# A change to a kernel

A Trainium2 kernel in raw Bass. Each change is traced through the code before it is run; then its result is given, and at the end why.

## The inputs

The reference program's inputs, by name, type and shape:

~~~text
x: float32 [64, 128, 256]
ctx_1024: float32 [64, 128, 256]
g_xattn: float32 [2]
g_ffn: float32 [2]
L0_ffn_w1: float32 [1024, 256]
L0_ffn_conv_w: float32 [1024, 1, 3]
L0_ffn_conv_b: float32 [1024]
L0_ffn_w2: float32 [256, 1024]
L1_xattn_Wq: float32 [256, 256]
L1_xattn_Wk: float32 [256, 256]
L1_xattn_Wv: float32 [256, 256]
L1_ffn_gate_weight: float32 [8, 256]
L1_ffn_e_score_correction_bias: float32 [8]
L1_ffn_gate_proj: float32 [8, 128, 256]
L1_ffn_up_proj: float32 [8, 128, 256]
L1_ffn_down_proj: float32 [8, 256, 128]
~~~

## The kernel

This version passes the check below. Parts that the changes do not touch are left out, as marked.

~~~python
from contextlib import ExitStack
import concourse.bass as bass
from concourse import mybir
F32 = mybir.dt.float32
F16 = mybir.dt.float16
ALU = mybir.AluOpType
ACT = mybir.ActivationFunctionType
AX = mybir.AxisListType
P = 128
TILES = 64
D = 256
DC = D // P
HEADS = 16
DH = D // HEADS
SLOT = 4 * DH
VW = 2 * DH
HG = 4
NG = HEADS // HG
PAIRS = HEADS // 2
UNROLL = 8
HID = 1024
HC = HID // P
GT = 4
GROUPS = TILES // GT
GW = GT * P
EXPERTS = 8
EGROUPS = 4
TOP = 2
WS = 32.0
# ... lines 30 to 32 left out
def reach(engine, semaphore, value):
    if isinstance(value, int) and value <= 0:
        return
    engine.wait_ge(semaphore, value)
# ... lines 37 to 44 left out
def head_of(g, k):
    return 8 * (g // 2) + 2 * k + g % 2, g % 2
def inside(t, count):
    return not isinstance(t, int) or 0 <= t < count
class Shared:
    pass
def load_stage(nc, io, m, sem):
# ... lines 52 to 60 left out
    with nc.Block() as block:
        @block.sync
        def _(sp):
            for c in range(chunks):
                sp.dma_start(m.x[:, c * per:(c + 1) * per, :], x_view[:, c * per:(c + 1) * per, :]).then_inc(x_in[c], 16)
            for c in range(chunks):
                sp.dma_start(m.ctx[:, c * per:(c + 1) * per, :], ctx_view[:, c * per:(c + 1) * per, :]).then_inc(ctx_in[c], 16)
            sp.wait_ge(ctx_in[0], 16)
        @block.scalar
        def _(act):
            act.dma_start(m.gates[:, 0:2], io["g_xattn"].rearrange("(a n) -> a n", a=1).broadcast_to([P, 2])).then_inc(gates_in, 16)
            act.dma_start(m.gates[:, 2:4], io["g_ffn"].rearrange("(a n) -> a n", a=1).broadcast_to([P, 2])).then_inc(gates_in, 16)
# ... lines 73 to 76 left out
        def _(pool):
# ... lines 78 to 82 left out
            nc.gpsimd.tensor_copy(m.ident16[:, :], m.ident32[:, :]).then_inc(const_made, 1)
# ... lines 84 to 86 left out
        def _(dve):
            for c in range(chunks):
                dve.wait_ge(x_in[c], 16)
                with dve.Fori(c * per // UNROLL, (c + 1) * per // UNROLL) as j:
                    for u in range(UNROLL):
                        nc.vector.bn_stats(m.stats[:, j * UNROLL + u, :], m.x[:, j * UNROLL + u, :])
def deviation_stage(nc, m, sem, name, start_loads=None):
# ... lines 94 to 97 left out
    with nc.Block() as block:
        if start_loads is not None:
            @block.sync
            def _(sp):
                start_loads(sp)
        @block.vector
        def _(dve):
            even_mean, even_dev, odd_mean, odd_dev = (m.stats[:, :, k] for k in (1, 2, 4, 5))
            nc.vector.tensor_tensor(m.mean2[:, :], even_mean, odd_mean, ALU.add).then_inc(joined, 1)
            nc.vector.tensor_tensor(m.root[:, :], even_mean, odd_mean, ALU.subtract).then_inc(joined, 1)
            nc.vector.tensor_tensor(m.rstd2[:, :], even_dev, odd_dev, ALU.add).then_inc(joined, 1)
            dve.wait_ge(joined, 3)
            nc.vector.tensor_scalar(m.mean2[:, :], m.mean2[:, :], 0.5, None, ALU.mult).then_inc(joined, 1)
            nc.vector.scalar_tensor_tensor(out=m.root[:, :], in0=m.root[:, :], scalar=D / 4.0, in1=m.root[:, :],
                                           op0=ALU.mult, op1=ALU.mult).then_inc(joined, 1)
            dve.wait_ge(joined, 5)
            nc.vector.tensor_tensor(m.rstd2[:, :], m.rstd2[:, :], m.root[:, :], ALU.add).then_inc(joined, 1)
            dve.wait_ge(joined, 6)
            nc.vector.tensor_scalar(m.rstd2[:, :], m.rstd2[:, :], 1.0 / D, LN_EPS, ALU.mult, ALU.add).then_inc(biased, 1)
            dve.wait_ge(rooted, 1)
            nc.vector.reciprocal(m.rstd2[:, :], m.root[:, :]).then_inc(inverted, 1)
            dve.wait_ge(inverted, 1)
        @block.scalar
        def _(act):
            act.wait_ge(biased, 1)
            nc.scalar.activation(m.root[:, :], m.rstd2[:, :], ACT.Sqrt).then_inc(rooted, 1)
def projection_weights(nc, io, m, w_hi, w_lo, psum, make_spread, sem):
    with ExitStack() as ctx:
        raw = ctx.enter_context(nc.sbuf_tensor("proj_raw", [P, 3, DC, D], F32))
        hi = ctx.enter_context(nc.sbuf_tensor("proj_hi", [P, 3, DC, D], F16))
        lo = ctx.enter_context(nc.sbuf_tensor("proj_lo", [P, 3, DC, D], F16))
        loaded, hi_ok, lo_ok, turned, copied = (sem(f"proj_{n}") for n in ("loaded", "hi_ok", "lo_ok", "turned", "copied"))
        def start_loads(sp):
            for n, name in enumerate(("L1_xattn_Wq", "L1_xattn_Wk", "L1_xattn_Wv")):
                sp.dma_start(raw[:, n, :, :], io[name].rearrange("(c p) d -> p c d", p=P)).then_inc(loaded, 16)
        deviation_stage(nc, m, sem, "deviation", start_loads)
        block = ctx.enter_context(nc.Block())
        @block.vector
        def _(dve):
            dve.wait_ge(loaded, 48)
            dve.wait_ge(hi_ok, 1)
            nc.vector.scalar_tensor_tensor(out=lo[:], in0=raw[:], scalar=WS, in1=hi[:], op0=ALU.mult, op1=ALU.subtract).then_inc(lo_ok, 1)
            for n in range(4):
                dve.wait_ge(turned, n + 1)
                dst = (w_hi, w_lo)[n // 2][:, n % 2, :]
                nc.vector.tensor_copy(dst, psum[n % 2][:, 0:6 * P]).then_inc(copied, 1)
            dve.wait_ge(copied, 4)
        @block.scalar
        def _(act):
            act.wait_ge(loaded, 48)
            nc.scalar.activation(hi[:], raw[:], ACT.Copy, scale=WS).then_inc(hi_ok, 1)
        @block.gpsimd
        def _(pool):
            make_spread(pool)
        @block.tensor
        def _(pe):
            for n in range(4):
                pe.wait_ge((hi_ok, lo_ok)[n // 2], 1)
                reach(pe, copied, n - 1)
                src = (hi, lo)[n // 2]
                for k in range(6):
                    last = nc.tensor.transpose(psum[n % 2][:, k * P:(k + 1) * P],
                                               src[:, k // 2, k % 2, (n % 2) * P:(n % 2 + 1) * P], m.ident16[:, :])
                last.then_inc(turned, 1)
def recycle(nc, held):
    nc.clear_and_free_semaphores(held)
    with nc.Block() as block:
        @block.sync
        def _(sp):
            sp.nop()
def attention_stage(nc, io, m, layer, sem_scope):
    L = layer
    scale = WS if layer else 1.0
    TL, SL, EL, VL = (n + L for n in (1, 2, 3, 4))
    FL, last_lag = VL + 1, VL + 2
    head = UNROLL * (-(-last_lag // UNROLL))
    with ExitStack() as ctx:
        held = []
        ctx.callback(recycle, nc, held)
        def sem(name):
            held.append(nc.alloc_semaphore(f"a{layer}_{name}"))
            return held[-1]
        def sb(name, shape, dt):
# ... lines 181 to 187 stand in the diff
            nc.gpsimd.memset(spread[:], scale * scale).then_inc(spread_made, 1)
            pool.wait_ge(spread_made, 1)
            nc.gpsimd.affine_select(out=spread[:], in_=spread[:], pattern=[[-1, PAIRS], [0, P]],
                                    compare_op=ALU.is_equal, fill=0.0, base=0, channel_multiplier=1).then_inc(spread_made, 1)
            pool.wait_ge(spread_made, 2)
            nc.gpsimd.affine_select(out=spread[:], in_=spread[:], pattern=[[-1, PAIRS], [0, P]],
                                    compare_op=ALU.not_equal, fill=scale * scale, base=-SLOT, channel_multiplier=1).then_inc(spread_made, 1)
# ... lines 195 to 205 stand in the diff
        else:
            out_t = bank("out_t")
        KR, VR = 2, (4 if layer else UNROLL)
        q_stack = sb("q_stack", [P, 2, HEADS, 4, DH], F16)
        k_stack = sb("k_stack", [P, KR, HEADS, 4, DH], F16)
        q_turned = sb("q_turned", [P, 4, HEADS // 2, P], F16)
        k_turned = sb("k_turned", [P, 4, HEADS // 2, P], F16)
        normed = sb("normed", [P, 2, D], F32)
        v_pad = sb("v_pad", [P, VR, HEADS, VW], F32)
        exp32 = sb("exp32", [P, 2, NG, HG * P], F32)
        out_t_sb = sb("out_t_sb", [P, NG, P], F32)
        maxes = sb("maxes", [P, HEADS], F32)
        neg_max = sb("neg_max", [P, 2, 2, SLOT], F16)
        neg_max_t = sb("neg_max_t", [P, 2, P], F16)
        rsum = sb("rsum", [P, HEADS], F32)
        mixed = sb("mixed", [P, 2, D], F32)
        gate = sb("gate", [P, 1], F32)
        if layer:
            split = sb("split", [P, 2, 4, D], F16)
            split_t = sb("split_t", [P, 2, 4 * DC, P], F16)
        made, nf_ok, qh_ok, ql_ok, kh_ok, kl_ok = (sem(n) for n in ("made", "nf_ok", "qh_ok", "ql_ok", "kh_ok", "kl_ok"))
        q_turn, k_turn, m_turn = sem("q_turn"), sem("k_turn"), sem("m_turn")
        q_copied, k_copied, m_copied = sem("q_copied"), sem("k_copied"), sem("m_copied")
        scores_ok, max_ok, neg_ok = sem("scores_ok"), sem("max_ok"), sem("neg_ok")
        scores_t_ok, exp_ok, v_ok = sem("scores_t_ok"), sem("exp_ok"), sem("v_ok")
        values_ok, evicted, out_ok, rsum_ok, out_read, fin_ok = (sem(n) for n in (
            "values_ok", "evicted", "out_ok", "rsum_ok", "out_read", "fin_ok"))
        if layer:
            nh_ok, nl_ok, ch_ok, cl_ok = sem("nh_ok"), sem("nl_ok"), sem("ch_ok"), sem("cl_ok")
            s_turn, s_copied, q_proj, kv_proj = sem("s_turn"), sem("s_copied"), sem("q_proj"), sem("kv_proj")
        with nc.Block() as block:
            @block.vector
            def _(dve):
                nc.vector.memset(q_stack[:, :, :, 3, :], 0.0).then_inc(made, 1)
                nc.vector.memset(neg_max[:], 0.0).then_inc(made, 1)
                nc.vector.memset(k_stack[:, :, :, 3, :], 0.0).then_inc(made, 1)
                nc.vector.memset(v_pad[:], 0.0).then_inc(made, 1)
                dve.wait_ge(made, 4)
                nc.vector.memset(k_stack[:, :, :, 3, 0:1], 1.0).then_inc(made, 1)
                nc.vector.memset(v_pad[:, :, :, DH:DH + 1], 1.0).then_inc(made, 1)
                nc.vector.tensor_scalar(gate[:], m.tanh_gates[:, layer:layer + 1], 1.0 / scale, None, ALU.mult).then_inc(made, 1)
                dve.wait_ge(made, 7)
            if not layer:
                @block.gpsimd
                def _(pool):
                    make_spread(pool)
        with nc.Block() as block:
            if layer:
                @block.sync
                def _(sp):
                    sp.wait_ge(cl_ok, 3 * EXPERTS)
                    load_experts(nc, sp, io, m)
# ... lines 258 to 308 stand in the diff
                        reach(pe, out_read, t)
                    for n in range(NG):
                        last = nc.tensor.transpose(out[:, n * P:(n + 1) * P], out_t_sb[:, n, :], m.ident32[:, :])
                    last.then_inc(out_ok, 1)
                def turn_stack(dst, stack, signal):
                    for n in range(PAIRS):
# ... lines 315 to 333 stand in the diff
                                last = nc.tensor.matmul(dst[:, 0:cols], split_t[:, u % 2, (part + source) * DC + c, :],
# ... lines 335 to 384 stand in the diff
                    run_turn, run_scores, run_exps, run_fin = (inside(i - lag, TILES) for lag in (TL, SL, EL, FL))
# ... lines 386 to 392 stand in the diff
                            reach(dve, nl_ok, i - 1)
                        else:
                            reach(dve, qh_ok, i - 1)
# ... lines 396 to 425 stand in the diff
                        nc.vector.tensor_tensor(mixed[:, uF % 2, :].rearrange("p (n r d) -> p r n d", r=2, d=DH),
                                                out[:, :].rearrange("p (r n d) -> p r n d", r=2, d=VW)[:, :, :, 0:DH],
# ... lines 428 to 443 stand in the diff
                        nc.vector.bn_stats(m.stats[:, t, :], m.x[:, t, :])
                run_steps(dve, step, UNROLL, head, TILES, last_lag)
# ... lines 446 to 462 stand in the diff
                            nc.scalar.activation(split[:, u % 2, 1, :], m.ctx[:, i, :], ACT.Copy).then_inc(ch_ok, 1)
                        else:
                            reach(act, k_turn, i - 1)
# ... lines 466 to 494 stand in the diff
                        reach(act, out_ok, t)
                        nc.scalar.activation(out_t_sb[:].rearrange("p n k -> p (n k)"), out_t[:, :], ACT.Copy).then_inc(evicted, 1)
                run_steps(act, step, UNROLL, head, TILES, last_lag)
            @block.gpsimd
            def _(pool):
                def step(i, u):
                    if inside(i, TILES):
                        if layer:
                            reach(pool, ch_ok, i + 1)
                            nc.gpsimd.tensor_tensor(split[:, u % 2, 3, :], m.ctx[:, i, :], split[:, u % 2, 1, :],
                                                    ALU.subtract).then_inc(cl_ok, 1)
                        else:
                            reach(pool, kh_ok, i + 1)
                            nc.gpsimd.tensor_tensor(k_stack[:, u % KR, :, 1, :], heads(m.ctx[:, i, :]), k_stack[:, u % KR, :, 0, :],
                                                    ALU.subtract).then_inc(kl_ok, 1)
                            nc.gpsimd.tensor_tensor(v_pad[:, u % VR, :, 0:DH], heads(m.ctx[:, i, :]),
                                                    gate[:, 0:1, None].broadcast_to([P, HEADS, DH]), ALU.mult).then_inc(v_ok, 1)
                            reach(pool, qh_ok, i + 1)
                            nc.gpsimd.tensor_tensor(q_stack[:, u % 2, :, 2, :], heads(normed[:, u % 2, :]), q_stack[:, u % 2, :, 0, :],
                                                    ALU.subtract).then_inc(ql_ok, 1)
                    if layer and inside(i, TILES):
                        reach(pool, nh_ok, i + 1)
                        nc.gpsimd.tensor_tensor(split[:, u % 2, 2, :], normed[:, u % 2, :], split[:, u % 2, 0, :],
                                                ALU.subtract).then_inc(nl_ok, 1)
                    if inside(i - FL, TILES):
                        t = i - FL
                        reach(pool, out_read, t + 1)
                        nc.gpsimd.tensor_tensor(m.x[:, t, :], m.x[:, t, :], mixed[:, (u - FL) % 2, :], ALU.add).then_inc(fin_ok, 1)
                run_steps(pool, step, UNROLL, head, TILES, last_lag)
def bitnet_stage(nc, io, m):
    lag, head = 3, 4
    with ExitStack() as ctx:
        def sem(name):
            return ctx.enter_context(nc.semaphore(f"b_{name}"))
        def sb(name, shape, dt=F32):
            return ctx.enter_context(nc.sbuf_tensor(f"b_{name}", shape, dt))
        def bank(name, dt=F32):
            return ctx.enter_context(nc.psum_tensor(f"b_{name}", [P, 2048 // (4 if dt == F32 else 2)], dt))
        turn = [bank("turn0", F16), bank("turn1", F16)]
        hid = [bank("hid0"), bank("hid1")]
        out = [bank("out0"), bank("out1")]
        peaks, spread_ps = bank("peaks"), bank("spread_ps")
        w1t = sb("w1t", [P, DC, HID], F16)
        w2t = sb("w2t", [P, HC, D], F16)
        taps = sb("taps", [P, HC, 3])
        conv_b = sb("conv_b", [P, HC])
        weight_mean = sb("weight_mean", [P, 2])
        in_back = sb("in_back", [P, 1])
        out_back = sb("out_back", [P, 1])
        with ExitStack() as prep:
            raw = [prep.enter_context(nc.sbuf_tensor(f"b_raw{n}", [P, 2048], F32)) for n in range(2)]
            scaled = [prep.enter_context(nc.sbuf_tensor(f"b_scaled{n}", [P, 2048], F32)) for n in range(2)]
            tern = [prep.enter_context(nc.sbuf_tensor(f"b_tern{n}", [P, 2048], F16)) for n in range(2)]
            rows = prep.enter_context(nc.sbuf_tensor("b_rows", [P, 2], F32))
            inverse = prep.enter_context(nc.sbuf_tensor("b_inverse", [P, 2], F32))
            w_in, taps_in, rows_ok, total_ok, chain, turned, copied, w1_in = (sem(n) for n in (
                "w_in", "taps_in", "rows_ok", "total_ok", "chain", "turned", "copied", "w1_in"))
            def start_loads(sp):
                sp.dma_start(raw[0][:].rearrange("p (c d) -> p c d", c=HC), io["L0_ffn_w1"].rearrange("(c p) d -> p c d", p=P)).then_inc(w1_in, 16)
                sp.dma_start(raw[1][:].rearrange("p (c d) -> p c d", c=DC), io["L0_ffn_w2"].rearrange("(c p) d -> p c d", p=P)).then_inc(w_in, 16)
                with nc.allow_non_contiguous_dma(reason="small"):
                    sp.dma_start(taps[:], io["L0_ffn_conv_w"].rearrange("(c p) a k -> p c (a k)", p=P)).then_inc(taps_in, 16)
                    sp.dma_start(conv_b[:], io["L0_ffn_conv_b"].rearrange("(c p) -> p c", p=P)).then_inc(taps_in, 16)
            deviation_stage(nc, m, sem, "deviation", start_loads)
            block = prep.enter_context(nc.Block())
            @block.tensor
            def _(pe):
# ... lines 562 to 564 left out
                for n in range(4):
                    reach(pe, copied, n - 1)
                    for k in range(8):
                        q = (n % 2) * 8 + k
                        a, b = (q % HC, q // HC) if n < 2 else (q % DC, q // DC)
                        width = D if n < 2 else HID
                        last = nc.tensor.transpose(turn[n % 2][:, k * P:(k + 1) * P],
                                                   tern[n // 2][:, a * width + b * P:a * width + (b + 1) * P], m.ident16[:, :])
                    last.then_inc(turned, 1)
            @block.vector
            def _(dve):
# ... lines 576 to 597 left out
                for n in range(4):
                    dve.wait_ge(turned, n + 1)
                    dst = w1t[:, n % 2, :] if n < 2 else w2t[:, 4 * (n % 2):4 * (n % 2) + 4, :].rearrange("p c d -> p (c d)")
                    nc.vector.tensor_copy(dst, turn[n % 2][:, :]).then_inc(copied, 1)
                dve.wait_ge(copied, 4)
        normed = sb("normed", [P, GT, D])
# ... lines 604 to 617 left out
        (norm_ok, in_ok, deq_ok, hi_ok, lo_ok, t_turn, t_copied, hid_ok, tap_r, tap_l, conv_ok, hidden_ok,
         peak_ok, peak_turn, mid_ok, diag_ok, spread_ok, mult_ok, ints_ok, out_ok, fin_ok) = (sem(n) for n in (
             "norm_ok", "in_ok", "deq_ok", "hi_ok", "lo_ok", "t_turn", "t_copied", "hid_ok", "tap_r", "tap_l", "conv_ok",
             "hidden_ok", "peak_ok", "peak_turn", "mid_ok", "diag_ok", "spread_ok", "mult_ok", "ints_ok", "out_ok", "fin_ok"))
        with nc.Block() as block:
            @block.tensor
            def _(pe):
# ... lines 625 to 634 left out
                def second_product(t, half):
# ... lines 636 to 643 left out
                    if half == 1:
                        last.then_inc(out_ok, 1)
# ... lines 646 to 674 left out
            def _(dve):
                def convolve(t, u, c):
                    reach(dve, tap_l, t * HC + (c + 1))
                    dst = hidden[:, u % 2, c, :].rearrange("p (t k) -> p t k", k=P)[:, :, 0:P - 1]
                    nc.vector.scalar_tensor_tensor(out=dst, in0=hid[c % 2][:, :].rearrange("p (t k) -> p t k", k=P)[:, :, 1:P],
                                                   scalar=taps[:, c, 2:3], in1=dst, op0=ALU.mult, op1=ALU.add).then_inc(tap_r, 1)
                def largest(t, u, half):
                    last = half == 1
                    reach(dve, hidden_ok, t * HC + (HC if last else HC // 2))
                    dst = peak_half if last else peak_t
# ... lines 685 to 744 left out
                def step(j, u):
                    for c in range(HC + 2):
                        if c < HC and inside(j - 1, GROUPS):
                            convolve(j - 1, u - 1, c)
                        if c == 1 and inside(j - 3, GROUPS):
                            t = j - 3
                            reach(dve, out_ok, t + 1)
                            for k in range(GT):
                                x = m.x[:, t * GT + k, :]
                                last = nc.vector.scalar_tensor_tensor(out=x, in0=out[k // 2][:, (k % 2) * D:(k % 2 + 1) * D],
# ... lines 755 to 777 left out
            def _(act):
                nc.scalar.preload_act_table(ACT.Silu)
                def split(j):
# ... lines 781 to 811 left out
            def _(pool):
                def step(j, u):
                    for c in range(HC):
                        if inside(j - 1, GROUPS):
# ... lines 816 to 818 left out
                            dst = hidden[:, (u - 1) % 2, c, :].rearrange("p (t k) -> p t k", k=P)[:, :, 1:P]
# ... lines 820 to 839 left out
def expert_stage(nc, io, m):
    lag, head = 2, 2
    with ExitStack() as ctx:
        def sem(name):
            return ctx.enter_context(nc.semaphore(f"e_{name}"))
        def sb(name, shape, dt=F32):
            return ctx.enter_context(nc.sbuf_tensor(f"e_{name}", shape, dt))
        def bank(name, dt=F32):
            return ctx.enter_context(nc.psum_tensor(f"e_{name}", [P, 2048 // (4 if dt == F32 else 2)], dt))
        turn = [bank("turn0", F16), bank("turn1", F16)]
        gate_ps, up_ps, weight_ps, route_ps = (bank(n) for n in ("gate_ps", "up_ps", "weight_ps", "route_ps"))
        out = [bank("out0"), bank("out1")]
        wt = {name: sb(f"{name}_t", [P, 2, DC, EXPERTS * P], F16) for name in ("gate", "up")}
# ... lines 853 to 859 left out
        with ExitStack() as prep:
# ... lines 861 to 872 left out
            def _(pool):
# ... lines 874 to 888 left out
            def _(act):
                for n in range(4):
# ... lines 891 to 893 left out
                    for c in range(DC if n else 0):
                        act.wait_ge(hi_turned, 2 * (n - 1) + c + 1)
                        dst, blocks = turned_to(n - 1, 0, c)
# ... lines 897 to 899 left out
            def _(dve):
                for n in range(4):
# ... lines 902 to 906 left out
                    for c in range(DC if n else 0):
                        dve.wait_ge(lo_turned, 2 * (n - 1) + c + 1)
                        dst, blocks = turned_to(n - 1, 1, c)
# ... lines 910 to 919 left out
            def _(pe):
# ... lines 921 to 929 left out
        normed = sb("normed", [P, GT, D])
        n_parts = sb("n_parts", [P, 2, GT, D], F16)
        n_turned = sb("n_turned", [P, 2, DC, 2, GT, P], F16)
        score = sb("score", [P, GT, EXPERTS])
# ... lines 934 to 951 left out
        with nc.Block() as block:
            @block.sync
            def _(sp):
# ... lines 955 to 964 left out
            def _(pe):
# ... lines 966 to 973 left out
                def down(t, e):
# ... lines 975 to 978 left out
                    for k in range(GT):
                        dst = out[k // 2][:, (k % 2) * D:(k % 2 + 1) * D]
# ... lines 981 to 1037 left out
            def _(dve):
# ... lines 1039 to 1090 left out
                def step(j, u):
# ... lines 1092 to 1097 left out
                    for e in range(EXPERTS):
                        if inside(j - 1, GROUPS):
                            expert(j - 1, u - 1, e)
                        if e == 0 and inside(j - 2, GROUPS):
                            t = j - 2
                            reach(dve, down_ok, t * EXPERTS + EXPERTS)
                            for k in range(GT):
                                x = m.x[:, t * GT + k, :]
                                last = nc.vector.scalar_tensor_tensor(out=x, in0=out[k // 2][:, (k % 2) * D:(k % 2 + 1) * D],
# ... lines 1107 to 1120 left out
            def _(act):
# ... lines 1122 to 1143 left out
            def _(pool):
# ... lines 1145 to 1154 left out
def build_program(nc, io):
    with ExitStack() as ctx:
        m = Shared()
        def sb(name, shape, dt=F32):
            return ctx.enter_context(nc.sbuf_tensor(name, shape, dt))
        def sem(name):
            return ctx.enter_context(nc.semaphore(name))
        m.x = sb("x", [P, TILES, D])
        m.gates, m.tanh_gates = sb("gates", [P, 4]), sb("tanh_gates", [P, 4])
        m.ident32, m.ident16 = sb("ident32", [P, P]), sb("ident16", [P, P], F16)
# ... lines 1165 to 1171 left out
        m.ctx = sb("ctx", [P, TILES, D])
# ... lines 1173 to 1186 left out
def kernel(**inputs):
# ... lines 1188 to 1192 left out
    arrays, io = {}, {}
    for name in _INS:
        a = np.ascontiguousarray(inputs[name])
        arrays[f"in_{name}"] = a
        io[name] = nc.dram_tensor(f"in_{name}", a.shape, mb.dt.from_np(a.dtype), kind="ExternalInput").ap()
# ... lines 1198 to 1201 left out
~~~

## The check

Each version is built for the chip and then run in the instruction-level simulator with its race detector on. The run must end, and the outputs must be finite and agree with the reference within bounds. A version can fail by a data race, a semaphore race, a deadlock, NaN or inf, wrong values, a read of memory that it has not written, or a refusal by the build. The simulator fills memory that was never written with NaN and refuses most reads of bytes that still belong to an earlier tile.

## Change 1, to the kernel above

~~~diff
--- before.py
+++ after.py
@@ -181,7 +181,13 @@
             return ctx.enter_context(nc.sbuf_tensor(f"a{layer}_{name}", shape, dt))
         def bank(name, dt=F32):
             return ctx.enter_context(nc.psum_tensor(f"a{layer}_{name}", [P, 2048 // (4 if dt == F32 else 2)], dt))
-        turn = [bank("turn0", F16), bank("turn1", F16)]
+        def banks(name):
+            return ctx.enter_context(nc.psum_tensor(f"a{layer}_{name}", [P, 2 * HG * P], F32))
+        if layer:
+            turn = q_bank = k_bank = bank("turn", F16)
+        else:
+            q_bank, k_bank = bank("turn0", F16), bank("turn1", F16)
+        score, score_t = banks("score"), banks("score_t")
         spread = sb("spread", [P, PAIRS, P], F16)
         spread_made = sem("spread_made")
         def make_spread(pool):
@@ -195,11 +201,10 @@
             pool.wait_ge(spread_made, 3)
         if layer:
             w_hi, w_lo = sb("w_hi", [P, DC, 3 * D], F16), sb("w_lo", [P, DC, 3 * D], F16)
-            projection_weights(nc, io, m, w_hi, w_lo, turn, make_spread, sem)
+            halves = [score[:, n * HG * P:(n + 1) * HG * P].bitcast(F16) for n in range(2)]
+            projection_weights(nc, io, m, w_hi, w_lo, halves, make_spread, sem)
         else:
             deviation_stage(nc, m, sem, "deviation")
-        score = [bank(f"score{n}") for n in range(1 if layer else 2)]
-        score_t = [bank("score_t0"), bank("score_t1")]
         out = bank("out")
         if layer:
             q_ps, kv_ps, out_t = bank("q_ps"), bank("kv_ps"), out
@@ -258,51 +263,55 @@
             heads = lambda ap: ap.rearrange("p (h d) -> p h d", h=HEADS)
             twice = lambda ap: ap.rearrange("p (h a d) -> p h a d", h=HEADS, a=1).broadcast_to([P, HEADS, 2, DH])
             block_of = lambda g: 2 * (g % 2) + g // 2
+            column = lambda half, k: slice((half * HG + k) * P, (half * HG + k + 1) * P)
+            neg_turned = (q_ps[:, D:2 * D].bitcast(F16) if layer else q_bank[:, :])[:, 0:P]
             @block.tensor
             def _(pe):
                 def turn_maxima(t, u):
                     reach(pe, neg_ok, t + 1)
-                    nc.tensor.transpose(score[-1][:, :].bitcast(F16)[:, 0:P], neg_max[:, u % 2, :, :].rearrange("p r n -> p (r n)"),
+                    nc.tensor.transpose(neg_turned, neg_max[:, u % 2, :, :].rearrange("p r n -> p (r n)"),
                                         m.ident16[:, :]).then_inc(m_turn, 1)
-                def do_scores(t, u, g, after_turn):
-                    if g == 0:
+                def do_scores(t, u, p):
+                    if p == 0:
                         reach(pe, q_copied, t + 1)
                         reach(pe, k_copied, t + 1)
-                    reach(pe, max_ok, t * NG + (g + 1 - len(score)))
-                    if g == len(score) - 1 and after_turn:
-                        reach(pe, m_copied, t)
+                    reach(pe, max_ok, t * 2 + p)
                     for k in range(HG):
-                        h, half = head_of(g, k)
-                        r = SLOT * half
-                        last = nc.tensor.matmul(score[g % len(score)][:, k * P:(k + 1) * P], q_turned[r:r + SLOT, u % 4, h // 2, :],
-                                                k_turned[r:r + SLOT, u % 4, h // 2, :], start=True, stop=True)
+                        for half in range(2):
+                            h, _ = head_of(2 * p + half, k)
+                            r = SLOT * half
+                            last = nc.tensor.matmul(score[:, column(half, k)], q_turned[r:r + SLOT, u % 4, h // 2, :],
+                                                    k_turned[r:r + SLOT, u % 4, h // 2, :], start=True, stop=True)
                     last.then_inc(scores_ok, 1)
-                def do_scores_t(t, u, g):
-                    if g == 0:
+                def do_scores_t(t, u, p):
+                    if p == 0:
                         reach(pe, m_copied, t + 1)
-                    reach(pe, exp_ok, t * NG + (g - 1))
+                    reach(pe, exp_ok, t * 2 + p)
                     for k in range(HG):
-                        h, half = head_of(g, k)
-                        r = SLOT * half
-                        dst = score_t[g % 2][:, k * P:(k + 1) * P]
-                        nc.tensor.matmul(dst, k_turned[r:r + SLOT, u % 4, h // 2, :], q_turned[r:r + SLOT, u % 4, h // 2, :],
-                                         start=True, stop=False)
-                        last = nc.tensor.matmul(dst, spread[r:r + SLOT, h // 2, :], neg_max_t[r:r + SLOT, u % 2, :], start=False, stop=True)
+                        for half in range(2):
+                            h, _ = head_of(2 * p + half, k)
+                            r = SLOT * half
+                            nc.tensor.matmul(score_t[:, column(half, k)], k_turned[r:r + SLOT, u % 4, h // 2, :],
+                                             q_turned[r:r + SLOT, u % 4, h // 2, :], start=True, stop=False)
+                        for half in range(2):
+                            h, _ = head_of(2 * p + half, k)
+                            r = SLOT * half
+                            last = nc.tensor.matmul(score_t[:, column(half, k)], spread[r:r + SLOT, h // 2, :],
+                                                    neg_max_t[r:r + SLOT, u % 2, :], start=False, stop=True)
                     last.then_inc(scores_t_ok, 1)
-                def do_values(t, u, g):
-                    reach(pe, exp_ok, t * NG + (g + 1))
-                    if g == 0:
-                        reach(pe, v_ok, t + 1)
-                        if layer:
-                            reach(pe, out_read, t)
-                        else:
-                            reach(pe, evicted, t)
-                    for k in range(HG):
-                        h, _ = head_of(g, k)
-                        last = nc.tensor.matmul(out_t[VW * k:VW * (k + 1), block_of(g) * P:(block_of(g) + 1) * P], v_pad[:, u % VR, h, :],
-                                                exp32[:, u % 2, g, k * P:(k + 1) * P], start=True, stop=True)
-                    if g == NG - 1:
-                        last.then_inc(values_ok, 1)
+                def do_values(t, u):
+                    reach(pe, exp_ok, t * 2 + 2)
+                    reach(pe, v_ok, t + 1)
+                    if layer:
+                        reach(pe, out_read, t)
+                    else:
+                        reach(pe, evicted, t)
+                    for g in range(NG):
+                        for k in range(HG):
+                            h, _ = head_of(g, k)
+                            last = nc.tensor.matmul(out_t[VW * k:VW * (k + 1), block_of(g) * P:(block_of(g) + 1) * P], v_pad[:, u % VR, h, :],
+                                                    exp32[:, u % 2, g, k * P:(k + 1) * P], start=True, stop=True)
+                    last.then_inc(values_ok, 1)
                 def turn_out(t):
                     reach(pe, evicted, t + 1)
                     if not layer:
@@ -315,19 +324,16 @@
                         last = nc.tensor.transpose(dst[:, n * P:(n + 1) * P], stack[:, 2 * n:2 * n + 2, :, :].rearrange("p h a d -> p (h a d)"),
                                                    m.ident16[:, :])
                     last.then_inc(signal, 1)
-                def turn_q(i, t, u):
-                    reach(pe, ql_ok, t + 1)
-                    if layer and inside(i - 1, TILES):
-                        reach(pe, s_copied, i)
-                    else:
-                        reach(pe, q_copied, t)
-                    turn_stack(turn[0], q_stack[:, u % 2, :, :, :], q_turn)
-                def turn_k(t, u):
-                    reach(pe, kl_ok, t + 1)
-                    reach(pe, k_copied, t)
-                    turn_stack(turn[1], k_stack[:, u % KR, :, :, :], k_turn)
                 if layer:
                     parts = ((0, w_hi), (0, w_lo), (2, w_hi))
+                    def turn_split(t, u):
+                        reach(pe, nl_ok, t + 1)
+                        reach(pe, cl_ok, t + 1)
+                        reach(pe, k_copied, t - 1)
+                        for n in range(4 * DC):
+                            last = nc.tensor.transpose(turn[:, n * P:(n + 1) * P],
+                                                       split[:, u % 2, n // DC, (n % DC) * P:(n % DC + 1) * P], m.ident16[:, :])
+                        last.then_inc(s_turn, 1)
                     def project(dst, first, cols, u, source, signal):
                         for n, (part, w) in enumerate(parts):
                             for c in range(DC):
@@ -335,50 +341,60 @@
                                                         w[:, c, first:first + cols], start=(n == 0 and c == 0), stop=(n == 2 and c == DC - 1))
                         last.then_inc(signal, 1)
                 def step(i, u):
-                    run_turn, run_scores, run_exps, run_values = (inside(i - lag, TILES) for lag in (TL, SL, EL, VL))
+                    run_turn, run_scores, run_exps, run_values, run_out = (inside(i - lag, TILES) for lag in (TL, SL, EL, VL, FL))
                     run_project = layer and inside(i - 1, TILES)
                     uT, uS, uE, uV = ((u - lag) % UNROLL for lag in (TL, SL, EL, VL))
                     if run_exps:
+                        if layer and inside(i - 2, TILES):
+                            reach(pe, ql_ok, i - 1)
                         turn_maxima(i - EL, uE)
+                    if run_project:
+                        turn_split(i - 1, (u - 1) % UNROLL)
+                    if run_scores:
+                        do_scores(i - SL, uS, 0)
+                    if layer and run_out:
+                        turn_out(i - FL)
+                    if run_exps:
+                        do_scores_t(i - EL, uE, 0)
+                    if run_turn:
+                        reach(pe, ql_ok, i - (TL - 1))
+                        if run_project:
+                            reach(pe, s_copied, i)
+                        elif not layer:
+                            reach(pe, q_copied, i - TL)
+                            if run_exps:
+                                reach(pe, m_copied, i - (EL - 1))
+                        turn_stack(q_bank, q_stack[:, uT % 2, :, :, :], q_turn)
+                    if run_scores:
+                        do_scores(i - SL, uS, 1)
+                    if not layer and run_out:
+                        turn_out(i - FL)
                     if run_project:
                         reach(pe, s_copied, i)
                         reach(pe, ql_ok, i - 1)
+                        if run_exps:
+                            reach(pe, m_copied, i - (EL - 1))
                         project(q_ps, 0, D, (u - 1) % UNROLL, 0, q_proj)
-                    for g in range(NG):
-                        if run_scores:
-                            do_scores(i - SL, uS, g, run_exps)
-                        if g == 0 and inside(i - FL, TILES):
-                            turn_out(i - FL)
-                        if g == 1 and run_turn:
-                            turn_q(i, i - TL, uT)
-                        if g == 2 and run_project:
-                            reach(pe, v_ok, i - 1)
-                            project(kv_ps, D, 2 * D, (u - 1) % UNROLL, 1, kv_proj)
-                        if g == 3 and layer and inside(i, TILES):
-                            reach(pe, nl_ok, i + 1)
-                            reach(pe, cl_ok, i + 1)
-                            if run_turn:
-                                reach(pe, q_copied, i - (TL - 1))
-                            else:
-                                reach(pe, s_copied, i)
-                            for n in range(4 * DC):
-                                last = nc.tensor.transpose(turn[0][:, n * P:(n + 1) * P],
-                                                           split[:, u % 2, n // DC, (n % DC) * P:(n % DC + 1) * P], m.ident16[:, :])
-                            last.then_inc(s_turn, 1)
-                        if run_values and g == 3:
-                            for values_g in range(NG):
-                                do_values(i - VL, uV, values_g)
-                        if run_exps:
-                            do_scores_t(i - EL, uE, g)
-                        if g == (1 if layer else 2) and run_turn:
-                            turn_k(i - TL, uT)
+                    if run_turn:
+                        reach(pe, kl_ok, i - (TL - 1))
+                        if layer:
+                            reach(pe, q_copied, i - (TL - 1))
+                        else:
+                            reach(pe, k_copied, i - TL)
+                        turn_stack(k_bank, k_stack[:, uT % KR, :, :, :], k_turn)
+                    if run_project:
+                        reach(pe, v_ok, i - 1)
+                        project(kv_ps, D, 2 * D, (u - 1) % UNROLL, 1, kv_proj)
+                    if run_exps:
+                        do_scores_t(i - EL, uE, 1)
+                    if run_values:
+                        do_values(i - VL, uV)
                 run_steps(pe, step, UNROLL, head, TILES, last_lag)
             @block.vector
             def _(dve):
-                def take_max(t, g):
-                    reach(dve, scores_ok, t * NG + (g + 1))
-                    nc.vector.tensor_reduce(maxes[:, g * HG:(g + 1) * HG],
-                                            score[g % len(score)][:, :].rearrange("p (h k) -> p h k", h=HG),
+                def take_max(t, p):
+                    reach(dve, scores_ok, t * 2 + (p + 1))
+                    nc.vector.tensor_reduce(maxes[:, p * PAIRS:(p + 1) * PAIRS], score[:, :].rearrange("p (h k) -> p h k", k=P),
                                             AX.X, ALU.max).then_inc(max_ok, 1)
                 def step(i, u):
                     run_front, run_project = inside(i, TILES), layer and inside(i - 1, TILES)
@@ -386,7 +402,29 @@
                     uT, uS, uE, uF = ((u - lag) % UNROLL for lag in (TL, SL, EL, FL))
                     if run_exps:
                         reach(dve, m_turn, i - (EL - 1))
-                        nc.vector.tensor_copy(neg_max_t[:, uE % 2, :], score[-1][:, :].bitcast(F16)[:, 0:P]).then_inc(m_copied, 1)
+                        nc.vector.tensor_copy(neg_max_t[:, uE % 2, :], neg_turned).then_inc(m_copied, 1)
+                    if run_project:
+                        reach(dve, s_turn, i)
+                        reach(dve, kv_proj, i - 2)
+                        nc.vector.tensor_copy(split_t[:, (u - 1) % 2, :, :], turn[:, :].rearrange("p (n k) -> p n k", k=P)).then_inc(s_copied, 1)
+                    if run_scores:
+                        reach(dve, neg_ok, i - SL)
+                        take_max(i - SL, 0)
+                    if run_turn:
+                        reach(dve, q_turn, i - (TL - 1))
+                        nc.vector.tensor_copy(q_turned[:, uT % 4, :, :], q_bank[:, :].rearrange("p (n k) -> p n k", k=P)).then_inc(q_copied, 1)
+                    if layer and inside(i - 2, TILES):
+                        reach(dve, kh_ok, i - 1)
+                        nc.vector.scalar_tensor_tensor(out=k_stack[:, (u - 2) % 2, :, 1, :], in0=heads(kv_ps[:, 0:D]), scalar=0.0,
+                                                       in1=k_stack[:, (u - 2) % 2, :, 0, :], op0=ALU.max, op1=ALU.subtract).then_inc(kl_ok, 1)
+                        reach(dve, values_ok, i - 5)
+                        nc.vector.tensor_scalar(v_pad[:, (u - 2) % VR, :, 0:DH], heads(kv_ps[:, D:2 * D]), 0.0, gate[:, 0:1],
+                                                ALU.max, ALU.mult).then_inc(v_ok, 1)
+                    if run_fin:
+                        t = i - FL
+                        reach(dve, out_ok, t + 1)
+                        sums = out[:, :].rearrange("p (n d) -> p n d", d=VW)
+                        nc.vector.reciprocal(rsum[:, :], sums[:, :, DH]).then_inc(rsum_ok, 1)
                     if run_front:
                         if layer:
                             reach(dve, nh_ok, i - 1)
@@ -396,30 +434,6 @@
                             reach(dve, ql_ok, i - 1)
                         nc.vector.tensor_scalar(normed[:, u % 2, :], m.x[:, i, :], m.mean[:, bass.ds(i, 1)], m.rstd[:, bass.ds(i, 1)],
                                                 ALU.subtract, ALU.mult).then_inc(nf_ok, 1)
-                    if run_scores:
-                        reach(dve, neg_ok, i - SL)
-                        take_max(i - SL, 0)
-                    if layer and inside(i - 2, TILES):
-                        reach(dve, kh_ok, i - 1)
-                        nc.vector.scalar_tensor_tensor(out=k_stack[:, (u - 2) % 2, :, 1, :], in0=heads(kv_ps[:, 0:D]), scalar=0.0,
-                                                       in1=k_stack[:, (u - 2) % 2, :, 0, :], op0=ALU.max, op1=ALU.subtract).then_inc(kl_ok, 1)
-                        reach(dve, values_ok, i - 5)
-                        nc.vector.tensor_scalar(v_pad[:, (u - 2) % VR, :, 0:DH], heads(kv_ps[:, D:2 * D]), 0.0, gate[:, 0:1],
-                                                ALU.max, ALU.mult).then_inc(v_ok, 1)
-                    if run_project:
-                        reach(dve, qh_ok, i)
-                        nc.vector.scalar_tensor_tensor(out=q_stack[:, (u - 1) % 2, :, 2, :], in0=heads(q_ps[:, 0:D]), scalar=0.0,
-                                                       in1=q_stack[:, (u - 1) % 2, :, 0, :], op0=ALU.max, op1=ALU.subtract).then_inc(ql_ok, 1)
-                    if run_scores:
-                        take_max(i - SL, 1)
-                    if run_fin:
-                        t = i - FL
-                        reach(dve, out_ok, t + 1)
-                        sums = out[:, :].rearrange("p (n d) -> p n d", d=VW)
-                        nc.vector.reciprocal(rsum[:, :], sums[:, :, DH]).then_inc(rsum_ok, 1)
-                    if run_turn:
-                        reach(dve, q_turn, i - (TL - 1))
-                        nc.vector.tensor_copy(q_turned[:, uT % 4, :, :], turn[0][:, :].rearrange("p (n k) -> p n k", k=P)).then_inc(q_copied, 1)
                     if run_fin:
                         reach(dve, rsum_ok, t + 1)
                         reach(dve, fin_ok, t - 1)
@@ -428,16 +442,16 @@
                                                 rsum[:, :].rearrange("p (r n) -> p r n", r=2)[:, :, :, None].broadcast_to([P, 2, PAIRS, DH]),
                                                 ALU.mult).then_inc(out_read, 1)
                     if run_scores:
-                        take_max(i - SL, 2)
+                        take_max(i - SL, 1)
+                    if run_project:
+                        reach(dve, qh_ok, i)
+                        nc.vector.scalar_tensor_tensor(out=q_stack[:, (u - 1) % 2, :, 2, :], in0=heads(q_ps[:, 0:D]), scalar=0.0,
+                                                       in1=q_stack[:, (u - 1) % 2, :, 0, :], op0=ALU.max, op1=ALU.subtract).then_inc(ql_ok, 1)
                     if run_scores:
-                        take_max(i - SL, 3)
-                        reach(dve, max_ok, (i - SL) * NG + NG)
+                        reach(dve, max_ok, (i - SL) * 2 + 2)
                         nc.vector.tensor_scalar(neg_max[:, uS % 2, :, 0:PAIRS].rearrange("p r (a k) -> p r a k", k=HG),
                                                 maxes[:, :].rearrange("p (a r k) -> p r a k", r=2, k=HG), -1.0 / (scale * scale), None,
                                                 ALU.mult).then_inc(neg_ok, 1)
-                    if layer and run_front:
-                        reach(dve, s_turn, i + 1)
-                        nc.vector.tensor_copy(split_t[:, u % 2, :, :], turn[0][:, :].rearrange("p (n k) -> p n k", k=P)).then_inc(s_copied, 1)
                     if inside(i - last_lag, TILES):
                         t = i - last_lag
                         reach(dve, fin_ok, t + 1)
@@ -446,17 +460,20 @@
             @block.scalar
             def _(act):
                 nc.scalar.preload_act_table(ACT.Exp)
-                def do_exp(t, u, g):
-                    reach(act, scores_t_ok, t * NG + (g + 1))
-                    if g == 0:
+                def do_exp(t, u, p):
+                    reach(act, scores_t_ok, t * 2 + (p + 1))
+                    if p == 0:
                         reach(act, values_ok, t - 1)
-                    nc.scalar.activation(exp32[:, u % 2, g, :], score_t[g % 2][:, :], ACT.Exp, scale=DH ** -0.5 / (scale * scale)).then_inc(exp_ok, 1)
+                    nc.scalar.activation(exp32[:, u % 2, 2 * p:2 * p + 2, :], score_t[:, :].rearrange("p (g n) -> p g n", g=2), ACT.Exp,
+                                         scale=DH ** -0.5 / (scale * scale)).then_inc(exp_ok, 1)
                 def step(i, u):
                     run_exps = inside(i - EL, TILES)
                     uE = (u - EL) % UNROLL
                     if not layer and isinstance(i, int) and i == head - 1:
                         for loaded in m.ctx_in[1:]:
                             act.wait_ge(loaded, 16)
+                    if run_exps:
+                        do_exp(i - EL, uE, 0)
                     if inside(i, TILES):
                         if layer:
                             reach(act, s_turn, i - 1)
@@ -466,29 +483,24 @@
                             nc.scalar.activation(k_stack[:, u % KR, :, 0:3:2, :], twice(m.ctx[:, i, :]), ACT.Copy).then_inc(kh_ok, 1)
                     if layer and inside(i - 1, TILES):
                         reach(act, q_proj, i)
-                        reach(act, k_turn, i - 2)
+                        reach(act, q_turn, i - 2)
                         nc.scalar.activation(q_stack[:, (u - 1) % 2, :, 0:2, :], twice(q_ps[:, 0:D]), ACT.Relu).then_inc(qh_ok, 1)
-                    if run_exps:
-                        do_exp(i - EL, uE, 0)
-                    if inside(i, TILES):
+                    if layer and inside(i, TILES):
                         reach(act, nf_ok, i + 1)
-                        if layer:
-                            nc.scalar.activation(split[:, u % 2, 0, :], normed[:, u % 2, :], ACT.Copy).then_inc(nh_ok, 1)
-                        else:
-                            reach(act, q_turn, i - 1)
-                            nc.scalar.activation(q_stack[:, u % 2, :, 0:2, :], twice(normed[:, u % 2, :]), ACT.Copy).then_inc(qh_ok, 1)
+                        nc.scalar.activation(split[:, u % 2, 0, :], normed[:, u % 2, :], ACT.Copy).then_inc(nh_ok, 1)
                     if run_exps:
                         do_exp(i - EL, uE, 1)
+                    if not layer and inside(i, TILES):
+                        reach(act, nf_ok, i + 1)
+                        reach(act, q_turn, i - 1)
+                        nc.scalar.activation(q_stack[:, u % 2, :, 0:2, :], twice(normed[:, u % 2, :]), ACT.Copy).then_inc(qh_ok, 1)
                     if inside(i - TL, TILES):
                         reach(act, k_turn, i - (TL - 1))
-                        nc.scalar.activation(k_turned[:, (u - TL) % 4, :, :], turn[1][:, :].rearrange("p (n k) -> p n k", k=P), ACT.Copy).then_inc(k_copied, 1)
-                    if run_exps:
-                        do_exp(i - EL, uE, 2)
+                        nc.scalar.activation(k_turned[:, (u - TL) % 4, :, :], k_bank[:, :].rearrange("p (n k) -> p n k", k=P), ACT.Copy).then_inc(k_copied, 1)
                     if layer and inside(i - 1, TILES):
                         reach(act, kv_proj, i)
+                        reach(act, k_turn, i - 2)
                         nc.scalar.activation(k_stack[:, (u - 1) % 2, :, 0:3:2, :], twice(kv_ps[:, 0:D]), ACT.Relu).then_inc(kh_ok, 1)
-                    if run_exps:
-                        do_exp(i - EL, uE, 3)
                     if inside(i - VL, TILES):
                         t = i - VL
                         reach(act, values_ok, t + 1)
~~~

### Trace

1. The diff, in order.
- Allocation: `score` and `score_t` become two-bank tensors `[P, 2 * HG * P]`. Layer 1 keeps one `turn` bank; layer 0 keeps two. `halves` views `score` as F16 for the weight preparation.
- `neg_turned`: the transposed maxima move from `score[-1]` to `q_bank` (layer 0) or the upper half of `q_ps` (layer 1).
- PE: scores and transposed scores go by pairs `p` of 8 heads; `turn_split` handles tile i-1; the step is reordered.
- DVE: two `take_max` calls of 8 heads; `split_t`, q copy, k/v and ql moved.
- ACT: two exponentials over two banks each; qh, kh and k copy moved, with new waits on `q_turn` and `k_turn`.

2. Does PSUM fit? Layer 0: turn0, turn1, score 2, score_t 2, out, out_t = 8 banks. Layer 1: turn 1, score 2, score_t 2, out, q_ps, kv_ps = 8. A partition has 8 banks, so both fit exactly. Each half of `score` is 512 F32 = 1024 F16, and the preparation uses `0:6 * P` = 768. Its `dve.wait_ge(copied, 4)` ends those reads before the pipeline.

3. Do matmul outputs stay in a bank and out of row-tile conflicts? `column(half, k)` starts at half*512 + k*128 and is 128 wide, so half 0 is always bank 0 and half 1 bank 1. Rows are r = 0 or 64. The Trainium skill's PSUM page forbids two row tiles in one bank at a time; here each row tile owns its bank. In `do_scores_t` the order is start h0, start h1, accumulate h0, accumulate h1, so a bank never has two open groups. Closed.

4. Head layout. For p=1, half=1, k=2, `head_of(3, 2)` gives 8+4+1 = 13, half 1. The max lands at 8 + 4 + 2 = 14, which `(a r k)` reads as a=1, r=1, k=2, the old g*HG+k position. Exponentials write `2 * p:2 * p + 2`, hence g = 2p+half. Both match. The multi-bank reads are a DVE reduce and an ACT activation, engines allowed to read PSUM; their SBUF outputs are F32.

5. Reuse counts. `do_scores` waits `max_ok` t*2+p, meaning every earlier reduction; `do_scores_t` waits `exp_ok` t*2+p. Tile 10, p=1 needs 21: tiles 0 to 9 give 20, plus pair 0. `do_values` waits t*2+2. `exp32` slot t%2 is rewritten after `values_ok` t-1, so tile t-2 was consumed. All close.

6. Layer 0, `q_bank` (TL=1, SL=2, EL=3). At step i PE writes `neg_turned` for tile i-3; the bank was last read by the DVE q copy of tile i-2, count i-1. No explicit `q_copied` wait of i-1 precedes it. Is it ordered? `turn_maxima` waits `neg_ok` i-2, which DVE raises in its step i-1, after that q copy in the same queue, and after a `max_ok` wait on a later DVE reduction. The Trainium skill states VectorE is strict FIFO and that the next op waits for the pipe to drain; its stale-read warning concerns read-after-write, whereas this is an earlier read. The order holds. In the other direction, the q transpose waits `m_copied` i-2, covering tile i-3, and `q_copied` i-1. For i=10, maxima of tile 7 follow q copy 9 through `neg_ok` 8, then q of tile 9 waits `m_copied` 8.

7. Layer 1, `q_ps` (TL=2, SL=3, EL=4, VL=5, FL=6). Maxima at step i follow `ql_ok` i-1, the DVE read of tile i-2; that DVE op waited `qh_ok`, so ACT is finished too. `project` waits `m_copied` i-3, covering tile i-4. At i=66, `inside(64, TILES)` is false, but step 65 waited `ql_ok` 64, the final one. The transpose clears the bank's bits, yet the next projection begins with start=True over its columns. Closed.

8. Layer 1, the single `turn` bank cycles split, q, k. `turn_split(i-1)` waits `k_copied` i-2, tile i-3, exactly the k turned in step i-1. The q transpose waits `s_copied` i. The k transpose waits `q_copied` i-1. At i=2 split 1 follows split 0 with `k_copied` 0 skipped, but the step-1 `project` waited `s_copied` 1. At i=65 there is no split, so q of tile 63 follows k of tile 62: `do_scores(62, ., 0)` earlier in that step waited `k_copied` 63. Closed.

9. SBUF reuse, layer 1. `split_t` slot waits `kv_proj` i-2, tile i-3. ACT `q_stack` for tile i-1 waits `q_turn` i-2; `k_stack` waits `k_turn` i-2; both free tile i-3. `split` for tile i waits `s_turn` i-1, tile i-2, and nh, cl, nl follow it. `v_pad` has 4 slots and tile i-2 waits `values_ok` i-5, tile i-6. `kv_ps` is rewritten after `v_ok` i-1, with kl waited by the k transpose. `q_turned` and `k_turned` have four slots: tile i-2 replaces tile i-6, whose last read was step i-2, before PE's signal for the new turn; the skill has matmuls complete in order. Closed.

10. Deadlock, layer 1, one middle step. DVE: m copy, s copy (PE has split before scores), max 0, q copy, k/v (kh from ACT step i-1), out, normed, mixed, max 1, ql. PE's q transpose needs s copy; scores p1 needs max 0; project q needs ql of step i-1; k transpose needs kl, which DVE does after q copy. DVE's ql needs qh, which needs `q_proj`, issued before k. ACT then waits `nf_ok`, which precedes ql on DVE. Exp 1 needs only scores_t p1, which needs exp 0. `do_values` needs `out_read` i-5, tile i-6, from this DVE step, whose `turn_out` came early on PE. ACT's eviction comes last. No cycle.

11. Deadlock, layer 0. DVE's `out_ok` wait precedes normed; PE reaches `turn_out` after scores p1, needing only max 0. PE's q and k transposes need ql and kl of tile i-1, done by Pool in step i-1. ACT's exp 1 precedes qh and needs no current normed. `k_copied` of tile i-2 for scores is ACT step i-1. The extra `out_read` wait in `turn_out` is for an earlier tile. No cycle.

12. Weighing: no fault is found. The riskiest access is the layer-0 maxima transpose into `q_bank`, closed by `reach(pe, neg_ok, t + 1)` with DVE queue order behind it; next is the shared `turn` bank, closed by `reach(pe, k_copied, t - 1)`. The forecast is a pass, with the residual risk in how that implied DVE order is judged.

Verdict before the run: it passes the check (chance of passing: 83 in 100).

### Result

The version passed the check. It also gave the right result on a Trainium2 chip.

## Why change 1 passed

A near version failed with a data race:

~~~text
PsumBankConflict: PSUM bank conflict (core 0): PE WRITE(a1_q_ps) and the earlier DVE READ(a1_q_ps) both use PSUM bank 6, partitions 0-31, and nothing orders them: the earlier instruction is DVE instruction #1649 and engine PE is only synchronized with DVE instructions through #1648.
[cut]
~~~

From that version to this one:

~~~diff
--- before.py
+++ after.py
@@ -346,4 +346,6 @@
                     uT, uS, uE, uV = ((u - lag) % UNROLL for lag in (TL, SL, EL, VL))
                     if run_exps:
+                        if layer and inside(i - 2, TILES):
+                            reach(pe, ql_ok, i - 1)
                         turn_maxima(i - EL, uE)
                     if run_project:
@@ -442,12 +444,13 @@
                     if run_scores:
                         take_max(i - SL, 1)
+                    if run_project:
+                        reach(dve, qh_ok, i)
+                        nc.vector.scalar_tensor_tensor(out=q_stack[:, (u - 1) % 2, :, 2, :], in0=heads(q_ps[:, 0:D]), scalar=0.0,
+                                                       in1=q_stack[:, (u - 1) % 2, :, 0, :], op0=ALU.max, op1=ALU.subtract).then_inc(ql_ok, 1)
+                    if run_scores:
                         reach(dve, max_ok, (i - SL) * 2 + 2)
                         nc.vector.tensor_scalar(neg_max[:, uS % 2, :, 0:PAIRS].rearrange("p r (a k) -> p r a k", k=HG),
                                                 maxes[:, :].rearrange("p (a r k) -> p r a k", r=2, k=HG), -1.0 / (scale * scale), None,
                                                 ALU.mult).then_inc(neg_ok, 1)
-                    if run_project:
-                        reach(dve, qh_ok, i)
-                        nc.vector.scalar_tensor_tensor(out=q_stack[:, (u - 1) % 2, :, 2, :], in0=heads(q_ps[:, 0:D]), scalar=0.0,
-                                                       in1=q_stack[:, (u - 1) % 2, :, 0, :], op0=ALU.max, op1=ALU.subtract).then_inc(ql_ok, 1)
                     if inside(i - last_lag, TILES):
                         t = i - last_lag
~~~

Layer 1 parks the transposed maxima in spare columns of a live bank: `neg_turned` is `q_ps[:, D:2 * D]`, while DVE reads `q_ps[:, 0:D]`. Different columns of one bank still collide; the PSUM skill page and the message agree on that rule.

At step i, `turn_maxima` writes for tile i-4 after `neg_ok` reaches i-3, which DVE raises in step i-1. In that same DVE step the `q_stack` subtraction reads `q_ps` for tile i-2. In the near version this read stood after the `neg_ok` instruction, so `neg_ok` did not cover it, and `reach(pe, ql_ok, i - 1)` came only later, before `project`. The message fits: PE was synchronized through #1648 (likely the `neg_ok` write), and the read was #1649 (likely the subtraction). The PE write is likely `turn_maxima`, since `project` already waited for `ql_ok`.

The passing version waits `reach(pe, ql_ok, i - 1)` before `turn_maxima` and also moves the subtraction ahead of `neg_ok`. Either edit alone was not run. The guard `inside(i - 2, TILES)` drops the wait at i=66, but step 65 has already waited for `ql_ok` 64, the last. ACT's read is covered because the subtraction waits `qh_ok`. The reverse order is held by `m_copied` i-3 before `project`.

The trace in hindsight. The forecast was right. Step 7 decided it: "Maxima at step i follow `ql_ok` i-1" is the exact wait that the near version lacked, and its end case at i=66 recounts correctly, with 64 increments complete. Step 12 ranked the layer-0 `q_bank` write as riskiest, while the near failure lay in the layer-1 `q_ps` write that step 7 had already closed. The pass settles, for the simulator, the doubt left in step 12 about order implied by `neg_ok` in layer 0. The stated correct chip result is consistent with it but does not prove every ordering. The step counts assume that `run_steps`, whose body is not printed, calls the steps in ascending order.

To carry over. When a scratch result is moved into unused columns of a PSUM bank that another engine reads, check that the writer waits for the last read of the whole bank, including a read issued just after the signal it already waits on.
